# A change to a kernel

A Trainium2 kernel in raw Bass. Each change is traced through the code before it is run; then its result is given, and at the end why.

## The inputs

From the reference program:

~~~python
kernel_name = 'mk_seq_postln_d1_jaxref_r8_7ab0b0'
_drawn_inputs = setup_inputs
def setup_inputs(seed: int=0):
    np.random.seed(seed)
    _w = jnp.asarray
    def _L0_attn_setup():
        import jax, jax.numpy as jnp
        import numpy as np
        import math
        HIDDEN = 128
        HEADS = 16
        HEAD = HIDDEN // HEADS
        B, N = (2, 256)
        NEG_INF = -10000.0
        key = jax.random.key(seed)
        k1, k2, k3, k4, k5 = jax.random.split(key, 5)
        s = 1.0 / math.sqrt(HIDDEN)
        return {'encodings': jax.random.normal(k1, (B, N, HIDDEN), dtype=jnp.float32), 'attn_w': jax.random.uniform(k2, (3 * HIDDEN, HIDDEN), minval=-s, maxval=s, dtype=jnp.float32), 'attn_b': jax.random.uniform(k3, (3 * HIDDEN,), minval=-s, maxval=s, dtype=jnp.float32), 'out_w': jax.random.uniform(k4, (HIDDEN, HIDDEN), minval=-s, maxval=s, dtype=jnp.float32), 'out_b': jax.random.uniform(k5, (HIDDEN,), minval=-s, maxval=s, dtype=jnp.float32)}
    _L0_attn_in = _L0_attn_setup()
    def _L0_ffn_setup():
        import jax, jax.numpy as jnp
        import numpy as np
        INT8_MAX = 127.0
        def _absmax_scale(x, axes):
            amax = jnp.max(jnp.abs(x), axis=axes, keepdims=True)
            return jnp.maximum(amax, 1e-12) / INT8_MAX
        key = jax.random.key(seed)
        k1, k2 = jax.random.split(key)
        lhs = jax.random.normal(k1, (4, 1024, 128), dtype=jnp.float32)
        rhs = jax.random.normal(k2, (128, 128), dtype=jnp.float32)
        return {'lhs': lhs, 'rhs': rhs}
    _L0_ffn_in = _L0_ffn_setup()
    _d = {'L0_attn_encodings': _L0_attn_in['encodings'], 'L0_attn_attn_w': _L0_attn_in['attn_w'], 'L0_attn_attn_b': _L0_attn_in['attn_b'], 'L0_attn_out_w': _L0_attn_in['out_w'], 'L0_attn_out_b': _L0_attn_in['out_b'], 'L0_ffn_rhs': _L0_ffn_in['rhs']}
    _x0 = _d['L0_attn_encodings']
    _d['L0_attn_encodings'] = jax.random.normal(jax.random.fold_in(jax.random.key(seed), 1), (16, 256, 128), dtype=_x0.dtype)
    del _x0
    return _d
def setup_inputs(seed=0):
    import zlib
    import numpy as np
    out = dict(_drawn_inputs(seed))
    spreads = {}
    factors = {}
    for name, (base, spread) in spreads.items():
        noise = np.random.default_rng([zlib.crc32(name.encode()), seed]).standard_normal(out[name].shape)
        drawn = base * np.exp(spread * noise) if base else spread * noise
        out[name] = jnp.asarray(drawn.astype(out[name].dtype))
    for name, factor in factors.items():
        out[name] = (out[name] * factor).astype(out[name].dtype)
    return out
~~~

## The kernel

This version passes the check below. Parts that the changes do not touch are left out, as marked.

~~~python
import concourse.bass as bass
from concourse import mybir
from contextlib import ExitStack
F32 = mybir.dt.float32
BF16 = mybir.dt.bfloat16
ACT = mybir.ActivationFunctionType
ALU = mybir.AluOpType
AX = mybir.AxisListType
NBATCH, TOK, DIM = 16, 256, 128
HEADS, HD = 16, 8
PAIRS = HEADS // 2
TILES = TOK // 128
KB = 64
PARTS = 3
Q_PART = (1, 0, 0, 2, 1, 0)
K_PART = (0, 0, 1, 0, 1, 2)
PART_SLOTS = (2, 1, 0, 0, 0, 0, 1, 2)
RUNS = ((1, 0), (4, 5))
assert all(PART_SLOTS[RUNS[w][r // 3] + r % 3] == part[r] for w, part in enumerate((Q_PART, K_PART)) for r in range(6))
NPROD = len(Q_PART)
ROWS = HD * NPROD
SHIFT_ROW = 124
DEPTH = SHIFT_ROW + 4
WARM = 10
QK_RING, XT_RING, RING = 4, 4, 3
SCALE = float(HD) ** -0.5
MASKED = -1e30
MAGIC = 12582912.0
INT8_MAX = 127.0
EPS = 1e-5
UNITS = [(b * KB, 4 * g + o, n) for g in range(2)
         for b, n in ((0, 2), (1, 2), (2, 4), (3, 4)) for o in range(0, 4, n)]
NU = len(UNITS)
LEAD = 10
PV_GROUPS = [(0, 1), (2, 3), (4,), (5,), (6, 7), (8, 9), (10,), (11,)]
NPV = len(PV_GROUPS)
PV_OF_UNIT = {u: n for n, us in enumerate(PV_GROUPS) for u in us}
ACT_BANKS, DVE_BANKS = 4, 3
ACT_EXTRAS = {1: [("v", 1)], 6: [("q", 4)], 7: [("k", 4)], 8: [("heads", -1)], 11: [("zq", -2)]}
DVE_EXTRAS = {2: [("ffn", -3)], 4: [("shift", 1)], 5: [("pv", -1)], 11: [("out", -1)]}
def real(b):
    return 0 <= b < NBATCH
def every_phase():
    return range(-4, NBATCH + 3)
def phases(phase, before={}):
    for b in every_phase():
        if b in before:
            before[b]()
        phase(b)
def max_unit(b, u):
    ahead, unit = divmod(u + LEAD, NU)
    return b + 1 + ahead, unit
def ring_places(unit_of, extras):
    names = []
    for b in every_phase():
        for u in range(NU):
            names.append(unit_of(b, u))
            names += [(what, b + ahead) for what, ahead in extras.get(u, ())]
    return {name: place for place, name in enumerate(n for n in names if real(n[1]))}
ACT_AT = ring_places(lambda b, u: ("exp", b, u), ACT_EXTRAS)
DVE_AT = ring_places(lambda b, u: ("max", *max_unit(b, u)), DVE_EXTRAS)
def build_program(nc, x, xt, wqkv_t, bqkv, wo_t, bo, rhs_t, out):
    ctx = ExitStack()
    with ctx:
        def sb(name, shape, dt=F32):
            return ctx.enter_context(nc.sbuf_tensor(name, shape, dt))
        def ps(name, shape, dt=F32):
            return ctx.enter_context(nc.psum_tensor(name, shape, dt))
        def sem(name):
            return ctx.enter_context(nc.semaphore(name))
        wqkv = sb("wqkv", [128, 3, DIM])
        wo = sb("wo", [128, DIM])
        bias = sb("bias", [128, 3])
        bo_all = sb("bo_all", [128, DIM])
        bo_sum = sb("bo_sum", [128, DIM])
# ... lines 76 to 92 left out
        xt_in = [sb(f"xt_in{i}", [128, TOK]) for i in range(XT_RING)]
# ... lines 94 to 103 left out
        shift = sb("shift", [128, 2, 32], BF16)
# ... lines 105 to 107 left out
        heads = sb("heads", [128, TILES, DIM])
# ... lines 109 to 112 left out
        zq = sb("zq", [128, TILES, DIM])
        zq_t = sb("zq_t", [128, TOK], BF16)
        zscale = sb("zscale", [128, 3, TILES])
        ffn = sb("ffn", [128, TILES, DIM])
# ... lines 117 to 121 left out
        image = [[nc.dram_tensor(f"image{w}{i}", (128, NPROD, TOK), BF16, kind="Internal").ap()
                  for i in range(QK_RING)] for w in "qk"]
        act_bank = [ps(f"act_bank{i}", [128, 512]) for i in range(ACT_BANKS)]
# ... lines 125 to 138 left out
        xt_loaded = [sem(f"xt_loaded{i}") for i in range(XT_RING)]
# ... lines 140 to 143 left out
        act_filled = sem("act_filled")
        act_emptied = sem("act_emptied")
        dve_filled = sem("dve_filled")
        dve_emptied = sem("dve_emptied")
        per = {}
        def signal(name, n=1):
            s = sem(name)
            per[name] = n
            return name, s
# ... lines 153 to 155 left out
        shift_made = signal("shift_made", 2)
# ... lines 157 to 168 left out
        def wait(eng, sig, b, n=None):
            if real(b):
                eng.wait_ge(sig[1], per[sig[0]] * b + (per[sig[0]] if n is None else n))
        def wait_ring(eng, sems, b, each, n=1):
            if real(b):
                eng.wait_ge(sems[b % len(sems)], 16 * (each * (b // len(sems)) + n))
        def wait_place(eng, semaphore, at, name):
            if real(name[1]):
                eng.wait_ge(semaphore, at[name] + 1)
        def tiles_of(bank, u):
            key, _, n = UNITS[u]
            e = TOK - key
            return bank[:, 0:n * e].rearrange("k (p q) -> k p q", q=e)
        POOL_FIRST = 14
        POOL_ROWS = POOL_FIRST + 2 * (QK_RING - 2)
        POOL_SETUP = POOL_ROWS + 3 * RING
        DVE_SETUP = 10
        block = ctx.enter_context(nc.Block())
        @block.sync
        def _(sp):
            sp.dma_start(xt_in[0][:, :], xt[0]).then_inc(xt_loaded[0], 16)
            sp.dma_start(wqkv[:, :, :], wqkv_t).then_inc(w_in, 16)
            sp.dma_start(bias[:, :], bqkv).then_inc(bias_in, 16)
            sp.dma_start(wo[:, :], wo_t).then_inc(wo_in, 16)
            sp.dma_start(bo_all[:, :], bo.rearrange("(a n) -> a n", a=1).to_broadcast([128, DIM])).then_inc(wo_in, 16)
            sp.dma_start(rhst[:, :], rhs_t).then_inc(rhs_in, 16)
            sp.dma_start(xt_in[1][:, :], xt[1]).then_inc(xt_loaded[1], 16)
            def load_xt(b):
                if not real(b) or b < 2:
                    return
                wait_place(sp, act_emptied, ACT_AT, ("v", b - XT_RING))
                sp.dma_start(xt_in[b % XT_RING][:, :], xt[b]).then_inc(xt_loaded[b % XT_RING], 16)
            def load_x(b):
                if not real(b):
                    return
                wait(sp, xb_made, b - RING)
                sp.dma_start(x_in[b % RING][:, :, :],
                             x[b].rearrange("(t p) d -> p t d", p=128)).then_inc(x_loaded[b % RING], 16)
            def write_image(b, half):
                if not real(b):
                    return
                wait(sp, qk_split, b, 3 + half)
                if half == 0:
                    wait_ring(sp, qk_loaded, b - QK_RING, 4, 4)
                for w in range(2):
                    at = RUNS[w][half]
                    sp.dma_start(image[w][b % QK_RING][:, 3 * half:3 * half + 3, :],
                                 qk_parts[b % 2][:, at:at + 3, :]).then_inc(image_written[b % QK_RING], 16)
            def read_image(b):
                if not real(b):
                    return
                wait_ring(sp, image_written, b, 4, 4)
                wait_place(sp, act_filled, ACT_AT, ("exp", b - QK_RING, NU - 1))
                slot = b % QK_RING
                for s in range(2):
                    rows = slice(s * ROWS, (s + 1) * ROWS)
                    q = image[0][slot].rearrange("(p s i) r q -> s (i r) p q", s=2, i=HD)
                    k = image[1][slot].rearrange("(p s i) r q -> s (i r) p q", s=2, i=HD)
                    sp.dma_start(q_move[slot][rows, :, :], q[s]).then_inc(qk_loaded[slot], 16)
                    sp.dma_start(k_stat[slot][rows, :, s, :], k[s]).then_inc(qk_loaded[slot], 16)
            def load_shift(b):
                if not real(b):
                    return
                wait_place(sp, dve_emptied, DVE_AT, ("shift", b))
                wait_place(sp, act_filled, ACT_AT, ("exp", b - QK_RING, NU - 1))
                for part in range(2):
                    row = SHIFT_ROW + 2 * part
                    sp.dma_start(q_move[b % QK_RING][row:row + 2, :, :].rearrange("s p (c q) -> s (p c) q", q=32),
                                 shift[:, part, :]).then_inc(shift_loaded, 16)
            def store(b):
                if not real(b):
                    return
                wait(sp, o_made, b)
                sp.dma_start(out[b].rearrange("(t p) d -> p t d", p=128), o[:, :, :]).then_inc(stored, 16)
            def set_shift_rows(slots):
                for i in slots:
                    sp.dma_start(k_stat[i][SHIFT_ROW:DEPTH, :, :, :],
                                 shift_on[SHIFT_ROW:DEPTH, :, :].unsqueeze(1).to_broadcast([4, PAIRS, 2, TOK])).then_inc(ones_loaded, 16)
            def first_rows_stand():
                sp.wait_ge(rows_set, 1)
                sp.wait_ge(pool_setup, 1)
            def next_rows_stand():
                sp.wait_ge(rows_set, 2)
                sp.wait_ge(pool_setup, POOL_FIRST)
                set_shift_rows((0, 1))
            def last_rows_stand():
                sp.wait_ge(pool_setup, POOL_ROWS)
                set_shift_rows(range(2, QK_RING))
            def phase(b):
                write_image(b + 3, 1)
                load_x(b)
                read_image(b + 3)
                load_xt(b + 5)
                load_shift(b + 1)
                write_image(b + 4, 0)
                store(b - 3)
# ... lines 265 to 267 left out
        def _(pool):
            done = [0]
            def step(ins):
                done[0] += 1
                ins.then_inc(pool_setup, 1)
                pool.wait_ge(pool_setup, done[0])
# ... lines 274 to 287 left out
            for row in (SHIFT_ROW, SHIFT_ROW + 2):
                step(pool.affine_select(out=shift_on[:, :, :], in_=shift_on[:, :, :], compare_op=ALU.not_equal, fill=1.0,
                                        base=-row, pattern=[[-1, 2], [0, TOK]], channel_multiplier=1))
            step(pool.memset(q_move[1][:, :, :].bitcast(F32), 0.0))
            assert done[0] == POOL_FIRST, done[0]
            def last_rows():
                for i in range(2, QK_RING):
                    step(pool.memset(q_move[i][:, :, :].bitcast(F32), 0.0))
                    step(pool.memset(k_stat[i][:, :, :, :].bitcast(F32), 0.0))
                assert done[0] == POOL_ROWS, done[0]
            def rest_of_setup():
                for i in range(RING):
                    step(pool.memset(v_stat[i][:, :, :, :], 0.0))
                for i in range(RING):
                    step(pool.memset(v_stat[i][0:64, :, :, HD:HD + 1], 1.0))
                    step(pool.memset(v_stat[i][64:128, :, :, 16 + HD:16 + HD + 1], 1.0))
                assert done[0] == POOL_SETUP, done[0]
            def split(b, last):
                if not real(b) or b == 0:
                    return
                first, second, third = part[b % 2]
                if not last:
                    wait_place(pool, act_emptied, ACT_AT, ("k", b))
                    wait(pool, qk_split, b - 1)
                    pool.tensor_tensor(qk_rest[:, :, :], qk_f[:, :, :], first,
                                       ALU.subtract).then_inc(qk_split[1], 1)
                    pool.tensor_copy(first_again[b % 2], first).then_inc(qk_split[1], 1)
                else:
                    wait(pool, qk_split, b, 3)
                    pool.tensor_tensor(third, qk_rest[:, :, :], second,
                                       ALU.subtract).then_inc(qk_split[1], 1)
            def add_bias(b):
                if not real(b):
                    return
                wait_ring(pool, x_loaded, b, 1)
                wait_place(pool, dve_emptied, DVE_AT, ("out", b - 1))
                pool.tensor_tensor(xb[:, :, :], x_in[b % RING][:, :, :],
                                   bo_sum[:, :].unsqueeze(1).to_broadcast([128, TILES, DIM]),
                                   ALU.add).then_inc(xb_made[1], 1)
            def norm_factors(b, n, have, made):
                if not real(b):
                    return
                t, m = rstd[n], moments[n]
                wait(pool, have, b)
                pool.tensor_scalar(t[:, 0, :], m[:, :, 1], EPS, 1.0, ALU.add, ALU.mult).then_inc(made[1], 1)
                wait(pool, made, b, 1)
                pool.tensor_tensor(t[:, 0, :], t[:, 0, :], minus_half[:, :], ALU.pow).then_inc(made[1], 1)
                wait(pool, made, b, 2)
                pool.tensor_tensor(t[:, 1, :], m[:, :, 0], t[:, 0, :], ALU.mult).then_inc(made[1], 1)
                wait(pool, made, b, 3)
                pool.tensor_scalar(t[:, 1, :], t[:, 1, :], -1.0, 0.0, ALU.mult, ALU.add).then_inc(made[1], 1)
            def add_residual(b):
                if not real(b):
                    return
                wait_place(pool, dve_emptied, DVE_AT, ("ffn", b))
                wait(pool, o_made, b - 1)
                pool.tensor_tensor(r[:, :, :], ffn[:, :, :], z[b % RING][:, :, :], ALU.add).then_inc(r_made[1], 1)
            def sum_stands():
                pool.wait_ge(dve_setup, DVE_SETUP)
            def phase(b):
                norm_factors(b - 2, 0, y_stats, rstd_made)
                add_bias(b - 1)
                add_residual(b - 3)
                norm_factors(b - 3, 1, r_stats, rstd2_made)
                split(b + 4, False)
                split(b + 4, True)
            phases(phase, {-3: last_rows, -1: rest_of_setup, 1: sum_stands})
        @block.scalar
        def _(act):
            def exponentials(b, u):
                if not real(b):
                    return
                key, p0, n = UNITS[u]
                cols = n * (TOK - key)
                at = ACT_AT["exp", b, u]
                wait(act, pv_done, b - 1, PV_OF_UNIT[u] + 1)
                act.wait_ge(act_filled, at + 1)
                act.activation(probs[u][:, 0:cols], act_bank[at % ACT_BANKS][:, 0:cols], ACT.Exp,
                               scale=SCALE).then_inc(act_emptied, 1)
            def qk_from_psum(b, w):
                if not real(b):
                    return
                at = ACT_AT["qk"[w], b]
                if w == 0:
                    wait(act, qk_split, b - 1, 1)
                    wait_ring(act, image_written, b - 2, 4, 4)
                act.wait_ge(act_filled, at + 1)
                src = act_bank[at % ACT_BANKS][:, 0:TOK]
                first, whole = part[b % 2][0][:, w, :], qk_f[:, w, :]
                if w == 1:
                    src = src.rearrange("c (b k) -> c b k", b=4)
                    first, whole = (d.rearrange("c (k b) -> c b k", b=4) for d in (first, whole))
                act.activation(first, src, ACT.Identity, bias=bias[:, w:w + 1])
                act.activation(whole, src, ACT.Identity, bias=bias[:, w:w + 1]).then_inc(act_emptied, 1)
            def v_from_psum(b):
                if not real(b):
                    return
                at = ACT_AT["v", b]
                if b == 0:
                    act.wait_ge(pool_setup, POOL_SETUP)
                wait(act, pv_done, b - RING)
                act.wait_ge(act_filled, at + 1)
                for s in range(2):
                    half = slice(64 * s, 64 * s + 64)
                    src = act_bank[at % ACT_BANKS][half, 0:TOK].rearrange("k (b p i) -> k b p i", b=4, i=HD)
                    last = act.activation(v_stat[b % RING][half, :, :, 16 * s:16 * s + HD], src, ACT.Copy)
                last.then_inc(act_emptied, 1)
            def pv_from_psum(b):
                if not real(b):
                    return
                wait(act, pv_done, b)
                wait_place(act, dve_filled, DVE_AT, ("pv", b - 1))
                act.activation(heads_t[:, :, :], pv_bank[:, :, :], ACT.Copy).then_inc(pv_out[1], 1)
            def heads_from_psum(b):
                if not real(b):
                    return
                at = ACT_AT["heads", b]
                wait_place(act, dve_filled, DVE_AT, ("out", b - 1))
                act.wait_ge(act_filled, at + 1)
                act.activation(heads_d[:, :], act_bank[at % ACT_BANKS][:, 0:TOK], ACT.Copy).then_inc(act_emptied, 1)
            def norm1(b):
                if not real(b):
                    return
                wait(act, rstd_made, b)
                wait_place(act, dve_emptied, DVE_AT, ("ffn", b - RING))
                for t in range(TILES):
                    act.activation(z[b % RING][:, t, :], y[:, t, :], ACT.Identity, bias=rstd[0][:, 1, t:t + 1],
                                   scale=rstd[0][:, 0, t:t + 1]).then_inc(z_made[1], 1)
            def round_z(b):
                if not real(b):
                    return
                wait(act, zscale_made, b)
                wait_place(act, act_filled, ACT_AT, ("zq", b - 1))
                for t in range(TILES):
                    act.activation(zq[:, t, :], z[b % RING][:, t, :], ACT.Copy, bias=MAGIC,
                                   scale=zscale[:, 2, t:t + 1]).then_inc(zq_made[1], 1)
            def zq_from_psum(b):
                if not real(b):
                    return
                at = ACT_AT["zq", b]
                wait_place(act, dve_filled, DVE_AT, ("ffn", b - 1))
                act.wait_ge(act_filled, at + 1)
                act.activation(zq_t[:, :], act_bank[at % ACT_BANKS][:, 0:TOK], ACT.Copy,
                               bias=-MAGIC).then_inc(act_emptied, 1)
            def norm2(b):
                if not real(b):
                    return
                wait(act, rstd2_made, b)
                if real(b - 1):
                    act.wait_ge(stored, 16 * b)
                for t in range(TILES):
                    act.activation(o[:, t, :], r[:, t, :], ACT.Identity, bias=rstd[1][:, 1, t:t + 1],
                                   scale=rstd[1][:, 0, t:t + 1]).then_inc(o_made[1], 1)
            act.wait_ge(warm_zeroed, 1)
            act.activation(table_taken[:, :], warm[:, 0:1], ACT.Exp).then_inc(warmed, 1)
            act.wait_ge(bias_in, 16)
            def phase(b):
                for u in range(NU):
                    exponentials(b, u)
                    if u == 1:
                        v_from_psum(b + 1)
                    if u == 3:
                        pv_from_psum(b - 1)
                    if u == 4:
                        norm1(b - 2)
                    if u == 6:
                        qk_from_psum(b + 4, 0)
                    if u == 7:
                        qk_from_psum(b + 4, 1)
                    if u == 8:
                        heads_from_psum(b - 1)
                    if u == 9:
                        round_z(b - 2)
                    if u == 10:
                        norm2(b - 3)
                    if u == 11:
                        zq_from_psum(b - 2)
            phases(phase)
        @block.vector
        def _(dve):
            def step(ins, n):
                ins.then_inc(dve_setup, 1)
                dve.wait_ge(dve_setup, n)
            dve.memset(warm[:, :].bitcast(F32), 0.0).then_inc(warm_zeroed, 1)
            for i in range(2):
                dve.memset(k_stat[i][:, :, :, :].bitcast(F32), 0.0).then_inc(rows_set, 1)
            dve.memset(part_max[:, :, :], MASKED).then_inc(rows_set, 1)
            dve.wait_ge(rows_set, 3)
            def rhs_scales():
                dve.wait_ge(pool_setup, 10)
                dve.wait_ge(bias_in, 16)
                step(dve.tensor_scalar(bv_all[:, :], ones[:, :], bias[:, 2:3], None, ALU.mult), 1)
                dve.wait_ge(rhs_in, 16)
                step(dve.tensor_reduce(rcol[:, 0:1], rhst[:, :], op=ALU.max, axis=AX.X, apply_absolute_value=True), 2)
                step(dve.tensor_scalar(rcol[:, 1:2], rcol[:, 0:1], 1e-12, 1.0 / INT8_MAX, ALU.max, ALU.mult), 3)
                step(dve.reciprocal(rcol[:, 2:3], rcol[:, 1:2]), 4)
            def set_up():
                step(dve.tensor_scalar(rhs_int[:, :], rhst[:, :], rcol[:, 2:3], MAGIC, ALU.mult, ALU.add), 5)
                step(dve.tensor_scalar(rhs_tq[:, :], rhs_int[:, :], MAGIC, None, ALU.subtract), 6)
                step(dve.tensor_scalar(rhs_diag[:, :], ident[:, :], rcol[:, 1:2], None, ALU.mult), 7)
                dve.wait_ge(pe_setup, 2)
                dve.wait_ge(wo_in, 32)
                step(dve.tensor_tensor(bo_sum[:, :], pv_bank[:, 0, 0:DIM], bo_all[:, :], ALU.add), 8)
                step(dve.tensor_copy(rhs_scale[:, :], pv_bank[:, 0, DIM:2 * DIM]), 9)
                dve.wait_ge(pe_setup, 3)
                dve.tensor_copy(rhs_q[:, :], pv_bank[:, 1, 0:64].bitcast(BF16)).then_inc(dve_setup, 1)
            def maxima(b, u):
                if not real(b):
                    return
                key, p0, n = UNITS[u]
                blk = key // KB
                at = DVE_AT["max", b, u]
                o32 = part_max[:, blk, :].rearrange("k (p c) -> k p c", c=8)[:, p0:p0 + n, 2 * blk:8]
                if u == 0:
                    wait(dve, max_joined, b - 1)
                dve.wait_ge(dve_filled, at + 1)
                dve.tensor_reduce(o32, dve_bank[at % DVE_BANKS][:, 0:n * (TOK - key)].rearrange("k (c q) -> k c q", q=32),
                                  op=ALU.max, axis=AX.X, apply_transpose=True).then_inc(dve_emptied, 1)
            def join_maxima(b):
                if not real(b):
                    return
                wait_place(dve, dve_emptied, DVE_AT, ("max", b, NU - 1))
                wait_place(dve, dve_filled, DVE_AT, ("shift", b - 1))
                dve.tensor_reduce(key_max[:, :], part_max[:, :, :].rearrange("k b c -> k c b"),
                                  op=ALU.max, axis=AX.X).then_inc(max_joined[1], 1)
            def second_part(b):
                if real(b):
                    wait(dve, qk_split, b, 2)
                    dve.tensor_copy(part[b % 2][1], qk_rest[:, :, :]).then_inc(qk_split[1], 1)
            def make_shift(b, step):
                if not real(b):
                    return
                at = DVE_AT["shift", b]
                turned = dve_bank[at % DVE_BANKS]
                if step == 0:
                    dve.wait_ge(dve_filled, at + 1)
                    dve.tensor_reduce(turned[:, 64:96], turned[:, 0:64].rearrange("c (w q) -> c q w", w=2),
                                      op=ALU.max, axis=AX.X, negate=True).then_inc(shift_made[1], 1)
                elif step == 1:
                    wait(dve, shift_made, b, 1)
                    if b > 0:
                        dve.wait_ge(shift_loaded, 32 * b)
                    dve.tensor_copy(shift[:, 0, :], turned[:, 64:96]).then_inc(shift_made[1], 1)
                else:
                    wait(dve, shift_made, b, 2)
                    dve.tensor_tensor(shift[:, 1, :], turned[:, 64:96], shift[:, 0, :],
                                      ALU.subtract).then_inc(dve_emptied, 1)
            def normalise(b, step):
                if not real(b):
                    return
                at = DVE_AT["pv", b]
                cols = dve_bank[at % DVE_BANKS][:, :].rearrange("q (h c) -> q h c", c=16)
                if step == 0:
                    dve.wait_ge(dve_filled, at + 1)
                    dve.reciprocal(rden[:, :], cols[:, :, HD]).then_inc(rden_made[1], 1)
                else:
                    wait(dve, rden_made, b)
                    wait_place(dve, act_filled, ACT_AT, ("heads", b - 1))
                    dve.tensor_tensor(heads[:, :, :].rearrange("q t (h i) -> q (t h) i", i=HD), cols[:, :, 0:HD],
                                      rden[:, :].unsqueeze(2).to_broadcast([128, 32, HD]),
                                      ALU.mult).then_inc(dve_emptied, 1)
            def first_sum(b, step):
                if not real(b):
                    return
                at = DVE_AT["out", b]
                if step == 0:
                    dve.wait_ge(dve_filled, at + 1)
                    wait(dve, xb_made, b)
                    wait(dve, z_made, b - 1)
                    dve.tensor_tensor(y[:, :, :], dve_bank[at % DVE_BANKS][:, 0:TOK].rearrange("q (t d) -> q t d", t=TILES),
                                      xb[:, :, :], ALU.add).then_inc(dve_emptied, 1)
                elif step == 1:
                    dve.wait_ge(dve_emptied, at + 1)
                    for t in range(TILES):
                        dve.bn_stats(stats[0][:, t, :], y[:, t, :]).then_inc(y_stats[1], 1)
                else:
                    wait(dve, y_stats, b, 2)
                    wait(dve, rstd_made, b - 1)
                    for t in range(TILES):
                        dve.bn_aggr(moments[0][:, t, :], stats[0][:, t, :]).then_inc(y_stats[1], 1)
            def scales(b, step):
                if not real(b):
                    return
                if step == 0:
                    wait(dve, z_made, b)
                    wait(dve, zq_made, b - 1)
                    wait_place(dve, dve_emptied, DVE_AT, ("ffn", b - 1))
                    dve.tensor_reduce(zscale[:, 0, :], z[b % RING][:, :, :], op=ALU.max, axis=AX.X,
                                      apply_absolute_value=True).then_inc(zscale_made[1], 1)
                elif step == 1:
                    wait(dve, zscale_made, b, 1)
                    dve.tensor_scalar(zscale[:, 1, :], zscale[:, 0, :], 1e-12, 1.0 / INT8_MAX, ALU.max,
                                      ALU.mult).then_inc(zscale_made[1], 1)
                else:
                    wait(dve, zscale_made, b, 2)
                    dve.reciprocal(zscale[:, 2, :], zscale[:, 1, :]).then_inc(zscale_made[1], 1)
            def scale_ffn(b):
                if not real(b):
                    return
                at = DVE_AT["ffn", b]
                dve.wait_ge(dve_filled, at + 1)
                wait(dve, r_made, b - 1)
                for t in range(TILES):
                    last = dve.scalar_tensor_tensor(out=ffn[:, t, :], in0=dve_bank[at % DVE_BANKS][:, t * DIM:(t + 1) * DIM],
                                                    scalar=zscale[:, 1, t:t + 1], in1=rhs_scale[:, :],
                                                    op0=ALU.mult, op1=ALU.mult)
                last.then_inc(dve_emptied, 1)
            def second_stats(b, step):
                if not real(b):
                    return
                if step == 0:
                    wait(dve, r_made, b)
                    for t in range(TILES):
                        dve.bn_stats(stats[1][:, t, :], r[:, t, :]).then_inc(r_stats[1], 1)
                else:
                    wait(dve, r_stats, b, 2)
                    wait(dve, rstd2_made, b - 1)
                    for t in range(TILES):
                        dve.bn_aggr(moments[1][:, t, :], stats[1][:, t, :]).then_inc(r_stats[1], 1)
            def phase(b):
                for u in range(NU):
                    maxima(*max_unit(b, u))
                    if u == 0:
                        first_sum(b - 2, 2)
                    if u == 1:
                        join_maxima(b + 1)
                    if u == 2:
                        scale_ffn(b - 3)
                    if u == 4:
                        make_shift(b + 1, 0)
                        second_stats(b - 3, 0)
                        make_shift(b + 1, 1)
                        second_stats(b - 3, 1)
                        make_shift(b + 1, 2)
                    if u == 5:
                        normalise(b - 1, 0)
                        scales(b - 2, 0)
                        normalise(b - 1, 1)
                    if u == 6:
                        scales(b - 2, 1)
                    if u == 7:
                        scales(b - 2, 2)
                    if u == 10 and b > -4:
                        second_part(b + 4)
                    if u == 11:
                        first_sum(b - 1, 0)
                        first_sum(b - 1, 1)
            rhs_scales()
            wait_place(dve, act_emptied, ACT_AT, ("k", 0))
            dve.tensor_tensor(qk_rest[:, :, :], qk_f[:, :, :], part[0][0],
                              ALU.subtract).then_inc(qk_split[1], 1)
            dve.tensor_copy(first_again[0], part[0][0]).then_inc(qk_split[1], 1)
            second_part(0)
            wait(dve, qk_split, 0, 3)
            dve.tensor_tensor(part[0][2], qk_rest[:, :, :], part[0][1],
                              ALU.subtract).then_inc(qk_split[1], 1)
            set_up()
            phases(phase)
        @block.tensor
        def _(pe):
            def act_ring(name):
                at = ACT_AT[name]
                if at >= ACT_BANKS:
                    pe.wait_ge(act_emptied, at + 1 - ACT_BANKS)
                return act_bank[at % ACT_BANKS]
            def dve_ring(name):
                at = DVE_AT[name]
                if at >= DVE_BANKS:
                    pe.wait_ge(dve_emptied, at + 1 - DVE_BANKS)
                return dve_bank[at % DVE_BANKS]
            def scores(b, u, bank, rows):
                key, p0, n = UNITS[u]
                tiles = tiles_of(bank, u)
                for j in range(n):
                    keys = k_stat[b % QK_RING][0:rows, p0 + j, :, :].rearrange("r s (k b) -> r (s k) b", b=4)[:, :, key // KB]
                    pe.matmul(tiles[:, j, :], keys, q_move[b % QK_RING][0:rows, p0 + j, key:TOK],
                              start=(j == 0), stop=False, skip_group_check=True)
                return pe.matmul(tiles[:, :, 0:KB], identb[:, :],
                                 causal[:, :].unsqueeze(1).to_broadcast([128, n, KB]), start=False,
                                 stop=True, skip_group_check=True)
            def scores_for_max(b, u):
                if not real(b):
                    return
                if u == 0:
                    wait_ring(pe, qk_loaded, b, 4, 4)
                scores(b, u, dve_ring(("max", b, u)), SHIFT_ROW).then_inc(dve_filled, 1)
            def scores_for_exp(b, u):
                if not real(b):
                    return
                if u == 0:
                    if b == 0:
                        pe.wait_ge(ones_loaded, 16 * QK_RING)
                    pe.wait_ge(shift_loaded, 32 * (b + 1))
                scores(b, u, act_ring(("exp", b, u)), DEPTH).then_inc(act_filled, 1)
            def pv(b, n):
                if not real(b):
                    return
                us = PV_GROUPS[n]
                if n == 0:
                    wait(pe, pv_out, b - 1)
                    wait_place(pe, act_emptied, ACT_AT, ("v", b))
                wait_place(pe, act_emptied, ACT_AT, ("exp", b, us[-1]))
                for u in us:
                    key, p0, m = UNITS[u]
                    g = p0 // 4
                    for j in range(m):
                        col = 32 * (p0 + j - 4 * g)
                        last = pe.matmul(pv_bank[col:col + 32, g, key:TOK], v_stat[b % RING][:, key // KB, p0 + j, :],
                                         tiles_of(probs[u], u)[:, j, :], start=(n == 0), stop=(key == 3 * KB),
                                         skip_group_check=True)
                last.then_inc(pv_done[1], 1)
            def turn_maxima(b):
                if not real(b):
                    return
                wait(pe, max_joined, b)
                bank = dve_ring(("shift", b))
                for s in range(2):
                    last = pe.matmul(bank[64 * s:64 * s + 64, 0:64], key_max[:, :], ident[:, 64 * s:64 * s + 64],
                                     start=True, stop=True)
                last.then_inc(dve_filled, 1)
            def project_qk(b, w):
                if not real(b):
                    return
                if w == 0:
                    wait_ring(pe, xt_loaded, b, 1)
                bank = act_ring(("qk"[w], b))
                pe.matmul(bank[:, 0:TOK], wqkv[:, w, :], xt_in[b % XT_RING][:, :],
                          start=True, stop=True).then_inc(act_filled, 1)
            def project_v(b):
                if not real(b):
                    return
                bank = act_ring(("v", b))
                for blk in range(4):
                    for s in range(2):
                        last = pe.matmul(bank[64 * s:64 * s + 64, blk * 64:(blk + 1) * 64],
                                         xt_in[b % XT_RING][:, blk * KB:(blk + 1) * KB],
                                         wqkv[:, 2, :].rearrange("c (p s i) -> c s p i", s=2, i=HD)[:, s],
                                         start=(blk == 0), stop=True, skip_group_check=True)
                last.then_inc(act_filled, 1)
            def turn_pv(b):
                if not real(b):
                    return
                wait(pe, pv_out, b)
                bank = dve_ring(("pv", b))
                for t in range(TILES):
                    for g in range(2):
                        c = (2 * t + g) * 128
                        last = pe.transpose(bank[:, c:c + 128], heads_t[:, g, t * 128:(t + 1) * 128], ident[:, :])
                last.then_inc(dve_filled, 1)
            def turn_heads(b):
                if not real(b):
                    return
                wait_place(pe, dve_emptied, DVE_AT, ("pv", b))
                bank = act_ring(("heads", b))
                for t in range(TILES):
                    last = pe.transpose(bank[:, t * 128:(t + 1) * 128], heads[:, t, :], ident[:, :])
                last.then_inc(act_filled, 1)
            def project_out(b):
                if not real(b):
                    return
                wait_place(pe, act_emptied, ACT_AT, ("heads", b))
                bank = dve_ring(("out", b))
                for t in range(TILES):
                    last = pe.matmul(bank[:, t * DIM:(t + 1) * DIM], heads_d[:, t * 128:(t + 1) * 128], wo[:, :],
                                     start=(t == 0), stop=True, skip_group_check=True)
                last.then_inc(dve_filled, 1)
            def turn_zq(b):
                if not real(b):
                    return
                wait(pe, zq_made, b)
                bank = act_ring(("zq", b))
                for t in range(TILES):
                    last = pe.transpose(bank[:, t * 128:(t + 1) * 128], zq[:, t, :], ident[:, :])
                last.then_inc(act_filled, 1)
            def feed_forward(b):
                if not real(b):
                    return
                wait_place(pe, act_emptied, ACT_AT, ("zq", b))
                bank = dve_ring(("ffn", b))
                for t in range(TILES):
                    last = pe.matmul(bank[:, t * DIM:(t + 1) * DIM], zq_t[:, t * 128:(t + 1) * 128], rhs_q[:, :],
                                     start=(t == 0), stop=True, skip_group_check=True)
                last.then_inc(dve_filled, 1)
            def setup():
                pe.wait_ge(wo_in, 32)
                pe.wait_ge(dve_setup, 7)
                pe.matmul(pv_bank[:, 0, 0:DIM], bv_all[:, :], wo[:, :], start=True, stop=True).then_inc(pe_setup, 1)
                pe.matmul(pv_bank[:, 0, DIM:2 * DIM], ones[:, :], rhs_diag[:, :], start=True, stop=True).then_inc(pe_setup, 1)
                pe.wait_ge(dve_setup, 9)
                pe.transpose(pv_bank[:, 1, 0:64].bitcast(BF16), rhs_tq[:, :], identb[:, :]).then_inc(pe_setup, 1)
                pe.wait_ge(dve_setup, 10)
            def warm_up(n):
                pe.wait_ge(warm_zeroed, 1)
                for _ in range(n):
                    last = pe.matmul(pv_bank[:, :, :], warm[:, 0:128], warm[:, :], start=True, stop=True)
                last.then_inc(warmed, 1)
            def phase(b):
                for u in range(NU):
                    scores_for_max(*max_unit(b, u))
                    scores_for_exp(b, u)
                    if b == -1 or (b == -2 and u >= NU - LEAD):
                        warm_up(1)
                    if u == 0:
                        pv(b - 1, 5)
                    if u == 1:
                        pv(b - 1, 6)
                        project_v(b + 1)
                    if u == 2:
                        pv(b - 1, 7)
                        feed_forward(b - 3)
                    if u == 4:
                        turn_maxima(b + 1)
                    if u == 5:
                        turn_pv(b - 1)
                        pv(b, 0)
                    if u == 6:
                        pv(b, 1)
                        project_qk(b + 4, 0)
                    if u == 7:
                        pv(b, 2)
                        project_qk(b + 4, 1)
                    if u == 8:
                        turn_heads(b - 1)
                    if u == 9:
                        pv(b, 3)
                    if u == 10:
                        pv(b, 4)
                    if u == 11:
                        project_out(b - 1)
                        turn_zq(b - 2)
            def setup_and_warm_up():
                setup()
                warm_up(WARM)
            pe.wait_ge(w_in, 16)
            phases(phase, {-2: setup_and_warm_up})
def kernel(L0_attn_encodings, L0_attn_attn_w, L0_attn_attn_b, L0_attn_out_w, L0_attn_out_b, L0_ffn_rhs):
    import numpy as np
# ... lines 825 to 839 left out
    args = [nc.dram_tensor(n, a.shape, mybir.dt.from_np(a.dtype), kind="ExternalInput").ap() for n, a in arrays.items()]
    out = nc.dram_tensor("out_dram", (NBATCH, TOK, DIM), F32, kind="ExternalOutput").ap()
# ... lines 842 to 845 left out
~~~

## The check

Each version is built for the chip and then run in the instruction-level simulator with its race detector on. The run must end, and the outputs must be finite and agree with the reference within bounds. A version can fail by a data race, a semaphore race, a deadlock, NaN or inf, wrong values, a read of memory that it has not written, or a refusal by the build. The simulator fills memory that was never written with NaN and refuses most reads of bytes that still belong to an earlier tile. The race detector takes semaphore waits and drains, with what follows from them, as order. Queue order serves between TensorE's matmuls and transposes, except in the row-tile case below; on another engine it does not order a compute instruction's write after an earlier compute instruction's read, whatever the distance. It also counts as data races, when nothing orders them, two engines on one PSUM bank and 32-partition quadrant, reads included; two matmuls from different row tiles of one tiling mode into one bank and quadrant; and two Pool instructions in which different Q7 cores both read or both write the same 16 partitions, the cores being counted from each operand's start partition. A wait on an engine's compute instruction covers its earlier compute instructions. Most reads of SBUF or PSUM bytes last written under another tensor's name are refused, padding included.

## Change 1, to the kernel above

~~~diff
--- before.py
+++ after.py
@@ -32,12 +32,13 @@
          for b, n in ((0, 2), (1, 2), (2, 4), (3, 4)) for o in range(0, 4, n)]
 NU = len(UNITS)
 LEAD = 10
-PV_GROUPS = [(0, 1), (2, 3), (4,), (5,), (6, 7), (8, 9), (10,), (11,)]
+PV_GROUPS = [(u, u + 1) for u in range(0, NU, 2)]
 NPV = len(PV_GROUPS)
 PV_OF_UNIT = {u: n for n, us in enumerate(PV_GROUPS) for u in us}
 ACT_BANKS, DVE_BANKS = 4, 3
-ACT_EXTRAS = {1: [("v", 1)], 6: [("q", 4)], 7: [("k", 4)], 8: [("heads", -1)], 11: [("zq", -2)]}
-DVE_EXTRAS = {2: [("ffn", -3)], 4: [("shift", 1)], 5: [("pv", -1)], 11: [("out", -1)]}
+ACT_EXTRAS = {1: [("v", 1)], 7: [("qk", 4)], 9: [("heads", -1)], 11: [("zq", -2)]}
+ACT_EMPTIED = {1: [("v", 1)], 8: [("qk", 4)], 9: [("heads", -1)], 11: [("zq", -2)]}
+DVE_EXTRAS = {3: [("ffn", -3)], 5: [("shift", 1), ("pv", -1)], 11: [("out", -1)]}
 def real(b):
     return 0 <= b < NBATCH
 def every_phase():
@@ -58,6 +59,8 @@
             names += [(what, b + ahead) for what, ahead in extras.get(u, ())]
     return {name: place for place, name in enumerate(n for n in names if real(n[1]))}
 ACT_AT = ring_places(lambda b, u: ("exp", b, u), ACT_EXTRAS)
+ACT_DONE = ring_places(lambda b, u: ("exp", b, u), ACT_EMPTIED)
+ACT_FREE = [max(ACT_DONE[name] for name in list(ACT_AT)[:n + 1]) for n in range(len(ACT_AT))]
 DVE_AT = ring_places(lambda b, u: ("max", *max_unit(b, u)), DVE_EXTRAS)
 def build_program(nc, x, xt, wqkv_t, bqkv, wo_t, bo, rhs_t, out):
     ctx = ExitStack()
@@ -196,7 +199,7 @@
             def load_xt(b):
                 if not real(b) or b < 2:
                     return
-                wait_place(sp, act_emptied, ACT_AT, ("v", b - XT_RING))
+                wait_place(sp, act_emptied, ACT_DONE, ("v", b - XT_RING))
                 sp.dma_start(xt_in[b % XT_RING][:, :], xt[b]).then_inc(xt_loaded[b % XT_RING], 16)
             def load_x(b):
                 if not real(b):
@@ -307,7 +310,7 @@
                     return
                 first, second, third = part[b % 2]
                 if not last:
-                    wait_place(pool, act_emptied, ACT_AT, ("k", b))
+                    wait_place(pool, act_emptied, ACT_DONE, ("qk", b))
                     wait(pool, qk_split, b - 1)
                     pool.tensor_tensor(qk_rest[:, :, :], qk_f[:, :, :], first,
                                        ALU.subtract).then_inc(qk_split[1], 1)
@@ -367,18 +370,20 @@
             def qk_from_psum(b, w):
                 if not real(b):
                     return
-                at = ACT_AT["qk"[w], b]
+                at = ACT_AT["qk", b]
                 if w == 0:
                     wait(act, qk_split, b - 1, 1)
                     wait_ring(act, image_written, b - 2, 4, 4)
-                act.wait_ge(act_filled, at + 1)
-                src = act_bank[at % ACT_BANKS][:, 0:TOK]
+                    act.wait_ge(act_filled, at + 1)
+                src = act_bank[at % ACT_BANKS][:, w * TOK:(w + 1) * TOK]
                 first, whole = part[b % 2][0][:, w, :], qk_f[:, w, :]
                 if w == 1:
                     src = src.rearrange("c (b k) -> c b k", b=4)
                     first, whole = (d.rearrange("c (k b) -> c b k", b=4) for d in (first, whole))
                 act.activation(first, src, ACT.Identity, bias=bias[:, w:w + 1])
-                act.activation(whole, src, ACT.Identity, bias=bias[:, w:w + 1]).then_inc(act_emptied, 1)
+                last = act.activation(whole, src, ACT.Identity, bias=bias[:, w:w + 1])
+                if w == 1:
+                    last.then_inc(act_emptied, 1)
             def v_from_psum(b):
                 if not real(b):
                     return
@@ -446,22 +451,21 @@
                     exponentials(b, u)
                     if u == 1:
                         v_from_psum(b + 1)
-                    if u == 3:
+                    if u == 4:
                         pv_from_psum(b - 1)
-                    if u == 4:
+                    if u == 5:
                         norm1(b - 2)
-                    if u == 6:
+                    if u == 7:
                         qk_from_psum(b + 4, 0)
-                    if u == 7:
+                    if u == 8:
                         qk_from_psum(b + 4, 1)
-                    if u == 8:
+                    if u == 9:
                         heads_from_psum(b - 1)
-                    if u == 9:
+                    if u == 10:
                         round_z(b - 2)
-                    if u == 10:
-                        norm2(b - 3)
                     if u == 11:
                         zq_from_psum(b - 2)
+                        norm2(b - 3)
             phases(phase)
         @block.vector
         def _(dve):
@@ -611,21 +615,21 @@
                         first_sum(b - 2, 2)
                     if u == 1:
                         join_maxima(b + 1)
-                    if u == 2:
+                    if u == 3:
                         scale_ffn(b - 3)
-                    if u == 4:
+                    if u == 5:
                         make_shift(b + 1, 0)
-                        second_stats(b - 3, 0)
+                        normalise(b - 1, 0)
                         make_shift(b + 1, 1)
-                        second_stats(b - 3, 1)
                         make_shift(b + 1, 2)
-                    if u == 5:
-                        normalise(b - 1, 0)
-                        scales(b - 2, 0)
                         normalise(b - 1, 1)
                     if u == 6:
+                        scales(b - 2, 0)
+                        second_stats(b - 3, 0)
+                    if u == 7:
                         scales(b - 2, 1)
-                    if u == 7:
+                        second_stats(b - 3, 1)
+                    if u == 8:
                         scales(b - 2, 2)
                     if u == 10 and b > -4:
                         second_part(b + 4)
@@ -633,7 +637,7 @@
                         first_sum(b - 1, 0)
                         first_sum(b - 1, 1)
             rhs_scales()
-            wait_place(dve, act_emptied, ACT_AT, ("k", 0))
+            wait_place(dve, act_emptied, ACT_DONE, ("qk", 0))
             dve.tensor_tensor(qk_rest[:, :, :], qk_f[:, :, :], part[0][0],
                               ALU.subtract).then_inc(qk_split[1], 1)
             dve.tensor_copy(first_again[0], part[0][0]).then_inc(qk_split[1], 1)
@@ -648,7 +652,7 @@
             def act_ring(name):
                 at = ACT_AT[name]
                 if at >= ACT_BANKS:
-                    pe.wait_ge(act_emptied, at + 1 - ACT_BANKS)
+                    pe.wait_ge(act_emptied, ACT_FREE[at - ACT_BANKS] + 1)
                 return act_bank[at % ACT_BANKS]
             def dve_ring(name):
                 at = DVE_AT[name]
@@ -685,8 +689,8 @@
                 us = PV_GROUPS[n]
                 if n == 0:
                     wait(pe, pv_out, b - 1)
-                    wait_place(pe, act_emptied, ACT_AT, ("v", b))
-                wait_place(pe, act_emptied, ACT_AT, ("exp", b, us[-1]))
+                    wait_place(pe, act_emptied, ACT_DONE, ("v", b))
+                wait_place(pe, act_emptied, ACT_DONE, ("exp", b, us[-1]))
                 for u in us:
                     key, p0, m = UNITS[u]
                     g = p0 // 4
@@ -705,14 +709,15 @@
                     last = pe.matmul(bank[64 * s:64 * s + 64, 0:64], key_max[:, :], ident[:, 64 * s:64 * s + 64],
                                      start=True, stop=True)
                 last.then_inc(dve_filled, 1)
-            def project_qk(b, w):
-                if not real(b):
-                    return
-                if w == 0:
-                    wait_ring(pe, xt_loaded, b, 1)
-                bank = act_ring(("qk"[w], b))
-                pe.matmul(bank[:, 0:TOK], wqkv[:, w, :], xt_in[b % XT_RING][:, :],
-                          start=True, stop=True).then_inc(act_filled, 1)
+            def project_qk(b):
+                if not real(b):
+                    return
+                wait_ring(pe, xt_loaded, b, 1)
+                bank = act_ring(("qk", b))
+                for w in range(2):
+                    last = pe.matmul(bank[:, w * TOK:(w + 1) * TOK], wqkv[:, w, :], xt_in[b % XT_RING][:, :],
+                                     start=(w == 0), stop=True, skip_group_check=True)
+                last.then_inc(act_filled, 1)
             def project_v(b):
                 if not real(b):
                     return
@@ -745,7 +750,7 @@
             def project_out(b):
                 if not real(b):
                     return
-                wait_place(pe, act_emptied, ACT_AT, ("heads", b))
+                wait_place(pe, act_emptied, ACT_DONE, ("heads", b))
                 bank = dve_ring(("out", b))
                 for t in range(TILES):
                     last = pe.matmul(bank[:, t * DIM:(t + 1) * DIM], heads_d[:, t * 128:(t + 1) * 128], wo[:, :],
@@ -762,7 +767,7 @@
             def feed_forward(b):
                 if not real(b):
                     return
-                wait_place(pe, act_emptied, ACT_AT, ("zq", b))
+                wait_place(pe, act_emptied, ACT_DONE, ("zq", b))
                 bank = dve_ring(("ffn", b))
                 for t in range(TILES):
                     last = pe.matmul(bank[:, t * DIM:(t + 1) * DIM], zq_t[:, t * 128:(t + 1) * 128], rhs_q[:, :],
@@ -787,32 +792,24 @@
                     scores_for_exp(b, u)
                     if b == -1 or (b == -2 and u >= NU - LEAD):
                         warm_up(1)
-                    if u == 0:
+                    if u == 1:
+                        pv(b - 1, 4)
+                        project_v(b + 1)
+                    if u == 3:
                         pv(b - 1, 5)
-                    if u == 1:
-                        pv(b - 1, 6)
-                        project_v(b + 1)
-                    if u == 2:
-                        pv(b - 1, 7)
                         feed_forward(b - 3)
-                    if u == 4:
+                    if u == 5:
                         turn_maxima(b + 1)
-                    if u == 5:
                         turn_pv(b - 1)
                         pv(b, 0)
-                    if u == 6:
+                    if u == 7:
                         pv(b, 1)
-                        project_qk(b + 4, 0)
-                    if u == 7:
+                        project_qk(b + 4)
+                    if u == 9:
                         pv(b, 2)
-                        project_qk(b + 4, 1)
-                    if u == 8:
                         turn_heads(b - 1)
-                    if u == 9:
+                    if u == 11:
                         pv(b, 3)
-                    if u == 10:
-                        pv(b, 4)
-                    if u == 11:
                         project_out(b - 1)
                         turn_zq(b - 2)
             def setup_and_warm_up():
~~~

### Trace

1. The diff, in order.
 - `PV_GROUPS`: eight groups become six pairs, so `NPV` = 6 and `PV_OF_UNIT[u]` = u//2 (semaphore `pv_done`).
 - `ACT_EXTRAS`: places "q" and "k" merge into "qk" after unit 7; heads moves to 9. `ACT_EMPTIED` gives an emptying order with "qk" after unit 8. `DVE_EXTRAS`: ffn after 3, shift and pv after 5.
 - `ACT_DONE`, `ACT_FREE`: new place tables for `act_emptied`; its printed waits switch to them.
 - `qk_from_psum`: both halves of one bank, one wait at w=0, one increment at w=1.
 - ACT phase: pv copy, norm1, qk, heads and round_z move one unit later; norm2 follows zq at 11.
 - DVE phase: scale_ffn to 3; shift interleaved with normalise at 5; scales and second_stats spread over 6 to 8.
 - `project_qk`: two matmuls into columns 0:256 and 256:512, one increment.
 - PE phase: calls moved to odd units.

2. Fill order, ACT ring. PE issues exp(b,u), then v at 1, `project_qk(b + 4)` at 7, `turn_heads` at 9 and `turn_zq` at 11: the order of `ACT_EXTRAS`. First places: phase -4 gives qk0=0, then qk1=1, qk2=2; phase -1 gives v0=3, qk3=4; phase 0 starts exp(0,0)=5. Each fill increments once. The orders agree, and the `real` filter treats both tables alike for the last phases, where qk drops out.

3. Emptying order. ACT runs exp7, qk half 0 without increment, exp8 with increment, qk half 1 with increment, exp9, heads. This is `ACT_EMPTIED`. With qk filled at place n, exp8 is n+1; emptied, exp8 is n and qk n+1. Could the bank be overwritten early? exp10 has place n+4: exp8=n+1, exp9=n+2, heads=n+3. It waits `ACT_FREE[n] + 1` = n+2, which needs both exp8 and qk half 1. exp11 waits `ACT_FREE[n+1]+1` = n+2 also. The running maximum never understates a place. `exponentials` retains the fill place for its bank, which is right. First trip: qk3 at 4 waits `ACT_FREE[0]+1` = 1, qk0 emptied.

4. Does half 1 read before the fill? Only w=0 waits `act_filled, at + 1`, but the single increment is on the second matmul, and a wait there covers both. Half 1 comes later on ACT behind that wait. PE has no write into that bank until exp10, so no bank conflict.

5. Accumulation in `project_qk`: `start=(w == 0)` clears the bank's bits on all four quadrants; the second matmul has start False on columns 256:512, whose bits are clear, so it overwrites. This is the disjoint-columns idiom the Trainium skill's PSUM page gives. 512 fp32 columns fill exactly one 2 KiB bank. The values are those of the two old banks.

6. Could any wait on `act_emptied` still use the old numbering? `load_xt`, `split`, the DVE start, `act_ring`, both waits of `pv`, `project_out` and `feed_forward` use `ACT_DONE` or `ACT_FREE`. Remaining `ACT_AT` waits are on `act_filled`, where fill places are correct. No "q" or "k" key remains in the printed code.

7. DVE ring. Order at 3: max, ffn; at 5: max, shift, pv. PE: `feed_forward` at 3, `turn_maxima` then `turn_pv` at 5, `project_out` at 11. DVE emptying at 5: make_shift 0, normalise 0, make_shift 1, make_shift 2 (increment: shift), normalise 1 (increment: pv). Orders match. Does normalise 0 before the shift increment close a cycle? pv's bank waits for place at-3, unit 5's sequence max3, ffn, max4, max5, shift, pv making that the second max before pv, already emptied. Shift's bank waits for ffn. `turn_pv` waits `pv_out`, from ACT at unit 4 after `pv_done(b-1)`, whose last group PE issued at unit 3. None depends on the shift increment, so no cycle.

8. PV waits. pv(b,0..3) at 5, 7, 9, 11 wait exp 1, 3, 5, 7; pv(b,4) and pv(b,5) at next phase's 1 and 3 wait exp 9 and 11. ACT's exp(b+1,8) needs group 4 and exp(b+1,10) group 5, both issued earlier in that phase. Exp(b+1,0) needs only group 0. Group 0 is still units 0 and 1, covering columns 0, 32, 64, 96 once with start, so g=1's columns still overwrite on first touch at units 6 and 7. pv(b,0) still waits `pv_out(b-1)`. `signal("pv_done", …)` is left out; `NPV` is used nowhere printed, so its count cannot be read there.

9. Other loops of waits. norm1 at 5 needs `rstd_made(b-2)`: DVE unit 0, then Pool's first work. scales 0 at 6 needs z from ACT 5; scales 2 at 8; round_z at 10; `turn_zq` at 11; zq_from_psum then norm2. norm2 needs r_stats from DVE 7 and Pool; Pool needs ffn at DVE 3 and `o_made(b-4)` from the previous phase. `split(b + 4, False)` needs qk at ACT 8, and `second_part` at DVE 10 follows it. ACT's qk half 0 needs `qk_split(b+3,1)` and `image_written(b+2)`, from earlier phases. SP's store waits norm2 at 11; the next SP loads after it serve later work, and `stored` concerns the store of the preceding phase. `turn_heads` at 9 follows normalise at 5; heads copy ACT 9; `project_out` 11. All forward.

10. Writes after reads at the moved places. rden: normalise 0 waits `dve_filled` for pv(b-1), whose PE ring waits lie past pv(b-2)'s emptying, so the older multiply is done. shift: `shift_loaded, 32 * b` covers both DMA readers, which followed make_shift 2's increment. stats[1]: `r_made(b-3)` follows `o_made(b-4)`, which follows Pool's use of all four r_stats(b-4). moments[1]: `rstd2_made(b-4)`. zscale: scales 0 waits the previous ffn's emptying and `zq_made`. ffn: `r_made(b-4)`. heads and heads_d keep their waits on the PE fills. qk_f: `qk_split(b-1, 1)` covers its reader, and Pool's wait on qk half 1 covers all four ACT writes.

11. Start-up: DVE waits `ACT_DONE["qk", 0]` = 0, so value 1, met by ACT in phase -4 at unit 8, after PE's phase -4 fill. ACT's qk1 in phase -3 needs `qk_split(0,1)`, made by DVE before `set_up`; PE's `setup` in phase -2 needs DVE's seventh step, which precedes any wait on PE. It closes.

12. No fault found. The riskiest access is PE's rewrite of the qk bank while its second half empties out of fill order; `pe.wait_ge(act_emptied, ACT_FREE[at - ACT_BANKS] + 1)` closes it. The unseen `pv_done` count is the residual doubt. The forecast is a pass.

Verdict before the run: it passes the check (chance of passing: 90 in 100).

### Result

The version passed the check. It also gave the right result on a Trainium2 chip.

## Why change 1 passed

A near version failed with a data race:

~~~text
PsumBankConflict: PSUM bank conflict (core 0): PE WRITE(dve_bank0) and the earlier DVE READ(dve_bank0) both use PSUM bank 4, partitions 0-31, and nothing orders them: the earlier instruction is DVE instruction #76 and engine PE is only synchronized with DVE instructions through #75.
Prior Instruction I-2150 : DVE TensorTensor wait:S[shift_made]>=6 out=[dt.bfloat16@shift_set+32:[[64, 128], [1, 32]]] in=[dt.float32@dve_bank0_set+64:[[512, 128], [1, 32]], dt.bfloat16@shift_set:[[64, 128], [1, 32]]] op=AluOpType.subtract  update:S[dve_emptied]++1
[cut]
~~~

From that version to this one:

~~~diff
--- before.py
+++ after.py
@@ -622,6 +622,6 @@
                         normalise(b - 1, 0)
                         make_shift(b + 1, 1)
+                        make_shift(b + 1, 2)
                         normalise(b - 1, 1)
-                        make_shift(b + 1, 2)
                     if u == 6:
                         scales(b - 2, 0)
~~~

The easiest place to break is DVE unit 5. `dve_emptied` is only a count, and `dve_ring` reads it as a place in `DVE_AT`, so increments must come in place order. `DVE_EXTRAS` lists `("shift", 1), ("pv", -1)`; here `make_shift(b + 1, 2)` increments before `normalise(b - 1, 1)`.

The near version swaps those two calls. Its message names the subtract of `make_shift` step 2, waiting `shift_made` >= 6, so batch 2 in phase 1. There `DVE_AT` gives shift 42 and pv 43; 42 % 3 = 0, the `dve_bank0` named. The next user, place 45, waits `dve_emptied` >= 43. In the near version the `normalise` multiply supplies that 43, likely the #75 through which PE is synchronized, while subtract #76 still reads the bank. In phases -1 and 0 pv is not real, so the swap is harmless there. Here 43 comes from the subtract itself.

The deciding rule, increments in place order, comes from the code; the message shows the break. The Trainium skill's PSUM page makes a TensorE write beside a VectorE read of one bank and quadrant a hardware error. The ACT ring's out-of-order qk emptying is held by `ACT_FREE`.

The trace in hindsight. The forecast was right. Step 7 decided it: it set shift's increment before pv's and matched both to `DVE_AT`.

Some places hold only in part of the phases. Step 3, "exp10 has place n+4": in phase 0 heads(-1) is not real; qk4 is 14 and exp10 is 17, n+3, so the bank's next user is exp11. Step 7, "Shift's bank waits for ffn": only in phases 3 to 13; in phase 1 shift 42 waits for place 39, unit 3's max. From phase 14 the maxes of units 3 to 5 are not real, so pv's place at-3 is no longer the second max before it, as step 7 says; it is the last max in phase 14 and an earlier pv after that. None of these changes the finding.

Step 8 left the `pv_done` count open because `signal("pv_done", …)` is left out; the pass settles that the unseen count works in the simulator.

To carry over. When a change reorders calls that increment a counted ring semaphore, check the order of the increments against the place table the waiters use, in a phase where every extra is real; where emptying leaves fill order, check that the wait takes its place from the emptying order, as `ACT_DONE` and `ACT_FREE` do here.
